# A change to a kernel

A Trainium2 kernel in raw Bass. Each change is traced through the code before it is run; then its result is given, and at the end why.

## The reference

~~~python
import numpy as np
import jax
import jax.numpy as jnp
def _softmax(x, axis=-1):
    return jax.nn.softmax(x, axis=axis)
def _gelu(x):
    return jax.nn.gelu(x, approximate=True)
def _silu(x):
    return jax.nn.silu(x)
def _sigmoid(x):
    return jax.nn.sigmoid(x)
def _layernorm(x, axis=-1, eps=1e-05):
    m = jnp.mean(x, axis=axis, keepdims=True)
    v = jnp.var(x, axis=axis, keepdims=True)
    return (x - m) / jnp.sqrt(v + eps)
def _scatter_add(tgt, idx, src, axis=0):
    return tgt.at[idx].add(src)
def _segment_sum(src, seg, n):
    return jax.ops.segment_sum(src, seg, n)
kernel_name = 'mk_adj_preln_d1_adj_r2_3937d6'
def setup_inputs(seed: int=0):
    np.random.seed(seed)
    _w = jnp.asarray
    def _rec_inputs():
        import jax
        import jax.numpy as jnp
        _gk = jax.random.key(seed)
        x = 7.22e-05 + 1 * jax.random.normal(jax.random.fold_in(_gk, 1), (8, 2048, 128), jnp.float32)
        _a = jax.random.bernoulli(jax.random.fold_in(_gk, 2), 0.000976562, (2048, 2048))
        _a = jnp.logical_or(_a, jnp.swapaxes(_a, -1, -2))
        _a = jnp.logical_or(_a, jnp.eye(2048, dtype=bool))
        _af = _a.astype(jnp.float32)
        _af = _af * jax.random.uniform(jax.random.fold_in(_gk, 3), (2048, 2048), jnp.float32, 0.05, 0.119748)
        adj = _af
        return (x, adj)
    x, adj = _rec_inputs()
    def _L0_gnn_setup():
        import jax, jax.numpy as jnp
        import numpy as np
        B, N, F_IN, F_OUT = (8, 2048, 128, 128)
        key = jax.random.key(seed)
        k1, k2, k3 = jax.random.split(key, 3)
        H = jax.random.normal(k1, (B, N, F_IN), dtype=jnp.float32)
        W = jax.random.normal(k2, (F_IN, F_OUT), dtype=jnp.float32) * (1.0 / np.sqrt(F_IN))
        A = jax.random.normal(k3, (N, N), dtype=jnp.float32) * (1.414 * np.sqrt(2.0 / (N + N)))
        return {'H': H, 'W': W, 'A': A}
    _L0_gnn_all = _L0_gnn_setup()
    _L0_gnn_in = {k: v for k, v in _L0_gnn_all.items() if k in ('W',)}
    del _L0_gnn_all
    return {'x': x, 'adj': adj, 'L0_gnn_W': _L0_gnn_in['W']}
def reference(x, adj, L0_gnn_W):
    import jax
    import jax.numpy as jnp
    def _L0_gnn_ref(H, W, A):
        import jax, jax.numpy as jnp
        import numpy as np
        B, N, F_IN, F_OUT = (8, 2048, 128, 128)
        HW = jnp.einsum('bnf,fo->bno', H, W)
        A_norm = jax.nn.relu((A + A.T) * 0.5)
        D = jnp.sum(A_norm, axis=1)
        D_safe = jnp.where(D > 0, D, 1.0)
        d_inv_sqrt = jnp.where(D > 0, D_safe ** (-0.5), 0.0)
        DAD = d_inv_sqrt[:, None] * A_norm * d_inv_sqrt[None, :]
        L_norm = jnp.eye(N, dtype=H.dtype) - DAD
        out = jnp.einsum('nm,bmo->bno', L_norm, HW)
        return jax.nn.relu(out)
    h = jnp.maximum(_layernorm(x, axis=-1), 0.0)
    x = x + _L0_gnn_ref(h, L0_gnn_W, adj)
    return x
_drawn_inputs = setup_inputs
def setup_inputs(seed=0):
    import zlib
    import numpy as np
    out = dict(_drawn_inputs(seed))
    spreads = {}
    factors = {}
    for name, (base, spread) in spreads.items():
        noise = np.random.default_rng([zlib.crc32(name.encode()), seed]).standard_normal(out[name].shape)
        drawn = base * np.exp(spread * noise) if base else spread * noise
        out[name] = jnp.asarray(drawn.astype(out[name].dtype))
    for name, factor in factors.items():
        out[name] = (out[name] * factor).astype(out[name].dtype)
    return out
~~~

## The kernel

This version passes the check below. Parts that the changes do not touch are left out, as marked.

~~~python
from contextlib import ExitStack
import concourse.bass as bass
from concourse import mybir
from concourse.alu_op_type import AluOpType as ALU
F32 = mybir.dt.float32
F16 = mybir.dt.float16
U32 = mybir.dt.uint32
ACT = mybir.ActivationFunctionType
AX_X = mybir.AxisListType.X
P = 128
GRP = 4
WIDE = GRP * P
# ... lines 13 to 15 left out
G_SCALE = 2.0 ** -16
# ... lines 17 to 19 left out
LN_SLOTS = 4
LN_OPS = 5
LN_RING = 3
# ... lines 23 to 26 left out
PAIR = 2
# ... lines 28 to 33 left out
TURNS = [(0, 8), (8, 16)]
# ... lines 35 to 45 left out
W_PART_AT = ((4, 3), (6, 3), (7, 4), (8, 4))
ACCS = 6
LAST_W_AT = ((0, 4), (1, 1))
SUMS = 3
POOL_UNITS = (2, 4)
EARLY = 4
LATE_H = (7, 9, 12, 14)
# ... lines 53 to 55 left out
H_EARLY = [-8, -7, -6, -6]
FORM_SLOTS = 4
PLAIN_ACCS = 4
def gnn_layer(nc, x, adj, w, out):
    B, N, F = x.shape
    T = N // P
    G = T // GRP
    QUARTERS = B // PAIR
    UNITS = T // PAIR
    HALF = T // 2
    PLAIN = QUARTERS * G // 2
    SLOTS = T * PLAIN
    PLAIN_TILES = PLAIN * PAIR
    TILES = 2 * PLAIN_TILES
# ... lines 70 to 78 left out
    done = {p: min(p + 1, len(steps) - 1) for p in pairs}
# ... lines 80 to 88 left out
    x_step = [0, 0, 0, 0]
    stat_slot = [-10, -10, -10, -10, -1, 0, 1, 2]
    h_slot = H_EARLY + list(LATE_H)
    h_slot += [19, 21, 24, 26, 29, 31, 34, 38]
    h_slot += [41, 44, 48, 51, 54, 57, 60, 63] + [69, 74, 79, 84, 89, 93, 98, 102]
    stat_slot += [max(h_slot[UNITS + k - k % LN_BATCH] - STAT_AHEAD, 0) + k % LN_BATCH for k in range(3 * UNITS)]
    pair_slot = {stat_slot[u]: u // LN_BATCH for u in range(EARLY + LN_BATCH - 1, QUARTERS * UNITS, LN_BATCH)}
# ... lines 96 to 98 left out
    for u in range(QUARTERS * UNITS):
        h_at.setdefault(h_slot[u], []).append(u)
        stat_at.setdefault(stat_slot[u], []).append(u)
    assert [u for slot in sorted(h_at) for u in h_at[slot]] == list(range(QUARTERS * UNITS))
    assert [u for slot in sorted(stat_at) for u in stat_at[slot]] == list(range(QUARTERS * UNITS))
    stage_rows = [(g, i) for i0, i1 in TURNS for g in range(2) for i in range(i0, i1)]
    stage_rows += [(tau // T, tau % T) for tau in range(2 * T, SLOTS)]
    def tiles_at(tau, at):
        ends = [2 * T - (TURNS[-1][1] - TURNS[-1][0])] + [T * (s + 1) for s in range(1, PLAIN - 1)]
        return [PAIR * s + at.index(tau - end) for s, end in enumerate(ends) if tau - end in at]
    def tile_of(e):
        if e < PLAIN_TILES:
            s, b = e // PAIR, e % PAIR
            return PAIR * (s // 2) + b, s % 2
# ... lines 113 to 122 stand in the diff
            return ctx.enter_context(nc.sbuf_tensor(name, shape, dt))
        def sem(name):
            return ctx.enter_context(nc.semaphore(name))
        S = sb("S", [P, T, N])
        L16 = S[:].bitcast(F16)
        hbuf = sb("hbuf", [P, QUARTERS * UNITS, 2, WIDE], F16)
        spare = sb("spare", [P, SPARES, WIDE], F16)
        g16 = sb("g16", [P, 2, 2, WIDE], F16)
        res = sb("res", [P, 2, WIDE])
        sums = sb("sums", [P, SUMS, WIDE])
        dsv = sb("dsv", [P, 2, WIDE])
        work = sb("work", [P, FORM_SLOTS, WIDE])
        form16 = work[:].bitcast(F16)
        ident = sb("ident", [P, P])
        w16 = sb("w16", [P, 2, P], F16)
        svec = sb("svec", [P, P])
        stats = sb("stats", [P, LN_SLOTS, GRP, 6])
# ... lines 140 to 150 left out
        deg_part = work[:, 0, 0:T * G].rearrange("p (t c) -> p t c", t=T)
        ps = ctx.enter_context(nc.psum_tensor("ps", [P, 8, WIDE], F32))
        p1_v, w_u = (work[:, i, :] for i in (2, 3))
        pair_buf = work[:, 0:2, :]
# ... lines 155 to 165 stand in the diff
        piece_at = {(row_tiles[i], g): t for t, (g, i) in enumerate(stage_rows[:STEPS])}
        def piece_of(t):
            if t < STEPS:
                return row_tiles[stage_rows[t][1]], stage_rows[t][0]
# ... lines 170 to 173 left out
        def upper(t):
            mt, g = piece_of(t)
            return L16[:, mt, (2 * g + 1) * WIDE:(2 * g + 2) * WIDE]
        def l_hi(t):
            return spare[:, t, :] if t < SPARES else upper(t - SPARES)
        def l_lo(t):
            mt, g = piece_of(t)
            return L16[:, mt, 2 * g * WIDE:(2 * g + 1) * WIDE]
        def s_piece(t):
            mt, g = piece_of(t)
            return S[:, mt, g * WIDE:(g + 1) * WIDE]
# ... lines 185 to 187 left out
        def back_lo(f, i):
            mt, g = back_at[f]
            return L16[:, mt + i, 2 * g * WIDE:(2 * g + 1) * WIDE]
        def back_hi(f, i):
            mt, g = back_at[f]
# ... lines 193 to 201 left out
        def a_home(q, a, part, p):
            if q == 0 or a == 1 and q < 3:
                half = a if q == 0 else 2 - q
                c0 = half * 2 * P
                if part == 0 and p == UNITS // 2 - 1:
                    return spare[:, 0:2, c0:c0 + 2 * P]
                u = HALF + 2 * p
                c0 += WIDE if part == 0 else 0
                return L16[:, u:u + 2, c0:c0 + 2 * P]
            home, half = {(1, 0): (0, 0), (2, 0): (1, 0), (3, 0): (2, 0), (3, 1): (0, 1)}[q, a]
            u = UNITS * home + 2 * p
            return hbuf[:, u:u + 2, part, half * 2 * P:(half + 1) * 2 * P]
        def a_operand(q, k, i):
            if k in (1, 2, 4):
                at = {1: 0, 2: 2, 4: 3}[k] * P
                return [hbuf[:, q * UNITS + i, part, at:at + P] for part in range(2)]
            a, c = {7: (0, 0), 5: (0, 1), 3: (1, 0), 6: (1, 1)}[k]
            return [a_home(q, a, part, i // 2)[:, i % 2, c * P:(c + 1) * P] for part in range(2)]
# ... lines 220 to 226 stand in the diff
        out_half = [sem(f"out_half{h}") for h in range(2)]
        ident_zero = sem("ident_zero")
        ident_ready = sem("ident_ready")
# ... lines 230 to 249 left out
        h_hi_ready = sem("h_hi_ready")
        h_lo_pool = sem("h_lo_pool")
        h_lo_ready = sem("h_lo_ready")
# ... lines 253 to 257 left out
        g_hi_ready = sem("g_hi_ready")
# ... lines 259 to 280 left out
        c21_ready = sem("c21_ready")
        rstd_ready = sem("rstd_ready")
        xn2_ready = sem("xn2_ready")
        sum_ready = sem("sum_ready")
# ... lines 285 to 291 stand in the diff
            if u < EARLY:
                eng.wait_ge(xn_ready, u + 1)
            else:
                eng.wait_ge(xn2_ready, u - EARLY + 1)
        def wait_h_lo(eng, count):
            first, last = POOL_UNITS
            if first < count <= last:
                eng.wait_ge(h_lo_pool, count - first)
            else:
                eng.wait_ge(h_lo_ready, count if count <= first else count - (last - first))
        def acc_bank(e):
            if e < PLAIN_TILES:
                return e % PLAIN_ACCS
            q, c = (e - PLAIN_TILES) // 4, (e - PLAIN_TILES) % 4
            return part_bank(q, [2, 3, 7, 4][c])
# ... lines 307 to 310 left out
        def wait_sum(eng, e):
            if e < PLAIN_TILES:
                eng.wait_ge(acc_done, e + 1)
            else:
                q, c = (e - PLAIN_TILES) // 4, (e - PLAIN_TILES) % 4
                eng.wait_ge([c11_ready, c12_ready, c22_ready, c21_ready][c], q + 1)
        def wait_spilled(eng):
            for s in t_out:
                eng.wait_ge(s, 16 * 3 * HALF // FORM_SLOTS)
# ... lines 320 to 324 left out
        def w_at(r, i):
# ... lines 326 to 328 left out
            tiles = [PLAIN_TILES + 4 * q + W_PART_AT.index((k, i))] if (k, i) in W_PART_AT else []
            if q and (k + len(ORDER), i) in W_PART_AT:
                tiles.append(PLAIN_TILES + 4 * (q - 1) + W_PART_AT.index((k + len(ORDER), i)))
            return tiles
# ... lines 333 to 340 left out
        def last_acc(h):
            cols = slice(h * WIDE // 2, (h + 1) * WIDE // 2)
            return ps[:, (part_at(QUARTERS - 1, 4) + h) % ACCS, cols], cols
        def last_prod(h):
            cols = slice(h * WIDE // 2, (h + 1) * WIDE // 2)
            return ps[:, 6 + (TILES - 1) % 2 if h == 0 else (PARTS + 1) % ACCS, cols], cols
        def dsv_slot(e):
            g = tile_of(e)[1]
            return g % 2, g + 1
# ... lines 350 to 369 stand in the diff
                    k1 = GRP if whole else k0 + GRP // 2
                    sp.dma_start(S[:, GRP * i + k0:GRP * i + k1, j * WIDE:(j + 1) * WIDE],
                                 adj_v[i][:, k0:k1, j * WIDE:(j + 1) * WIDE]).then_inc(done, 16)
            for s, (i, j) in enumerate(steps):
                load_adj(i, j)
                if s == 0:
# ... lines 376 to 391 stand in the diff
            def spill_form(n):
                sp.wait_ge(t_hi_ready, n + 1)
                sp.wait_ge(t_lo_ready, n + 1)
                sp.dma_start(t_forms[n % 3, n // 3], form16[:, n % FORM_SLOTS, :]).then_inc(t_out[n % FORM_SLOTS], 16)
            def reload_form(f):
                wait_spilled(sp)
                mt, g = back_at[f]
                lo, hi = slice(2 * g * WIDE, (2 * g + 1) * WIDE), slice((2 * g + 1) * WIDE, (2 * g + 2) * WIDE)
                back = t_forms[f].rearrange("i p (h c) -> h p i c", h=2)
                own = HALF - SPARES if f == 2 else HALF
                sp.dma_start(L16[:, mt:mt + own, hi], back[0, :, 0:own]).then_inc(t_in[f], 16)
                if own < HALF:
                    sp.dma_start(L16[:, T - SPARES:T, WIDE:2 * WIDE], back[0, :, own:HALF]).then_inc(t_in[f], 16)
                sp.dma_start(L16[:, mt:mt + HALF, lo], back[1]).then_inc(t_in[f], 16)
            def result(e):
                store_sums(e)
                if e + SUMS < TILES:
                    sp.wait_ge(out_done[e % SUMS], 16 * (e // SUMS + 1))
                    load_sums(e + SUMS)
            for k in range(UNITS):
                reload_x(k)
            for tau in range(SLOTS):
                for k in range(UNITS, 2 * UNITS):
                    if h_slot[k] == tau:
                        reload_x(k)
                for e in tiles_at(tau, STORE_AT):
                    result(e)
                for i in range(HALF):
                    for f in range(3):
                        if form_slot[i] + FORM_OUT[f] == tau:
                            spill_form(3 * i + f)
            sp.wait_ge(acc_done, PLAIN_TILES)
            reload_form(1)
            reload_form(0)
            reload_form(2)
# ... lines 427 to 435 stand in the diff
            for s in range(SUMS):
                sp.wait_ge(out_done[s], 16 * ((TILES - 2 - s) // SUMS + 1))
            for h in range(2):
                sp.wait_ge(out_half[h], 16)
        @block.gpsimd
        def _(pool):
            nc.gpsimd.memset(ident[:], 0.0).then_inc(ident_zero, 1)
            nc.gpsimd.memset(mhalf[:], -0.5).then_inc(ident_zero, 1)
            pool.wait_ge(ident_zero, 2)
            nc.gpsimd.affine_select(out=ident[:], in_=ident[:], compare_op=ALU.not_equal, fill=1.0, base=0,
                                    pattern=[[-1, P]], channel_multiplier=1).then_inc(ident_ready, 1)
            def normalise(first):
                k = first // LN_BATCH
                slot = first % LN_SLOTS
                neg_mean, v, y, t = (lnt[:, k % LN_RING, i, :] for i in range(4))
                mean_e, m2_e, mean_o, m2_o = (stats[:, slot:slot + LN_BATCH, :, i].rearrange("p u b -> p (u b)")
# ... lines 452 to 454 left out
                if first >= EARLY + LN_RING * LN_BATCH:
                    pool.wait_ge(xn2_ready, first - (LN_RING - 1) * LN_BATCH - EARLY)
                nc.gpsimd.tensor_tensor(t, mean_e, mean_o, ALU.subtract).then_inc(ln_halves, 1)
                nc.gpsimd.tensor_tensor(neg_mean, mean_e, mean_o, ALU.add).then_inc(ln_halves, 1)
                nc.gpsimd.tensor_tensor(v, m2_e, m2_o, ALU.add).then_inc(ln_halves, 1)
                pool.wait_ge(ln_halves, 6 * k + 1)
                nc.gpsimd.tensor_tensor(t, t, t, ALU.mult).then_inc(ln_halves, 1)
                pool.wait_ge(ln_halves, 6 * k + 2)
                nc.gpsimd.tensor_scalar(neg_mean, neg_mean, -0.5, 0.0, ALU.mult, ALU.add).then_inc(ln_halves, 1)
                pool.wait_ge(ln_halves, 6 * k + 4)
                nc.gpsimd.tensor_scalar(t, t, 0.25 * F, EPS * F, ALU.mult, ALU.add).then_inc(ln_halves, 1)
                pool.wait_ge(ln_halves, 6 * k + 6)
                nc.gpsimd.tensor_tensor(v, v, t, ALU.add).then_inc(ln_v_ready, 1)
# ... lines 468 to 470 left out
                nc.gpsimd.tensor_tensor(t, v, y, ALU.mult).then_inc(ln_chain, 1)
                pool.wait_ge(ln_chain, at + 2)
                nc.gpsimd.tensor_tensor(t, t, y, ALU.mult).then_inc(ln_chain, 1)
                pool.wait_ge(ln_chain, at + 3)
                nc.gpsimd.tensor_scalar(t, t, -0.5 * RSTD_SCALE, 1.5 * RSTD_SCALE, ALU.mult, ALU.add).then_inc(ln_chain, 1)
                pool.wait_ge(ln_chain, at + 4)
                nc.gpsimd.tensor_tensor(y, y, t, ALU.mult).then_inc(ln_chain, 1)
                pool.wait_ge(ln_chain, at + 5)
                if first >= EARLY:
                    nc.gpsimd.tensor_tensor(neg_mean, neg_mean, y, ALU.mult).then_inc(rstd_ready, 1)
                    return
# ... lines 482 to 488 stand in the diff
                        continue
                    pool.wait_ge(xn_raw, u - POOL_UNITS[0] + 1)
                    nc.gpsimd.tensor_scalar(xn_buf(u), xn_buf(u), 0.0, None, ALU.max).then_inc(xn_ready, 1)
            def scale_rows(g):
                if g >= 2:
                    pool.wait_ge(prod_taken, PLAIN_TILES - PAIR * (4 - g) + PAIR)
                nc.gpsimd.tensor_tensor(
# ... lines 496 to 498 left out
                    ALU.mult).then_inc(dsv_ready, 1)
            def add_x(e):
                pool.wait_ge(prod_taken, e + 1)
                pool.wait_ge(sums_in[e % SUMS], 16 * (e // SUMS + 1))
                nc.gpsimd.tensor_tensor(sums[:, e % SUMS, :], res[:, e % 2, :], sums[:, e % SUMS, :],
# ... lines 504 to 510 stand in the diff
                    split_h_lo(v)
            for tau in range(SLOTS):
                if tau in DSV_AT:
# ... lines 514 to 525 left out
        def _(act):
            act.wait_ge(ident_ready, 1)
            nc.scalar.activation(gmax[:, 3:4], ident[:, 0:1], ACT.Sqrt)
            def relu_s(s, k):
# ... lines 530 to 532 left out
                piece = S[:, n, i * WIDE:(i + 1) * WIDE]
                nc.scalar.activation(piece, piece, ACT.Relu, accum_out=deg_part[:, n, i:i + 1]).then_inc(s_ready, 1)
            def take_mirror(s, k):
# ... lines 536 to 538 left out
                nc.scalar.activation(S[:, r, j * WIDE:(j + 1) * WIDE], ps[:, 4 + k, :], ACT.Copy,
                                     accum_out=deg_part[:, r, j:j + 1]).then_inc(m_taken_act, 1)
            def normalise(u):
                k = u // LN_BATCH
                neg_mean, y = (lnt[:, k % LN_RING, i, :] for i in (0, 2))
                act.wait_ge(rstd_ready, k - EARLY // LN_BATCH + 1)
                last = [v for v in range(EARLY, u) if xn_bank(v) == xn_bank(u)][-1:]
                if last:
# ... lines 547 to 558 stand in the diff
                mt, g = piece_of(t)
                if mt // GRP == g:
                    act.wait_ge(s_diag, mt + 1)
                if t >= T3_FROM:
                    act.wait_ge(t3_ready, t - T3_FROM + 1)
                    nc.scalar.activation(l_hi(t), s_piece(t), ACT.Copy).then_inc(l_hi_ready, 1)
                else:
                    cols = slice(0, WIDE // 2 if t == 0 else WIDE)
                    nc.scalar.activation(l_hi(t)[:, cols], s_piece(t)[:, cols], ACT.Copy,
                                         scale=dneg[:, mt:mt + 1]).then_inc(l_hi_ready, 1)
            def scale_b12(i):
                b12 = s_piece(chain_of("T3", i))
                nc.scalar.activation(b12, b12, ACT.Copy, scale=dneg[:, i:i + 1]).then_inc(b12_ready, 1)
            def split_t_hi(n):
# ... lines 573 to 575 left out
                nc.scalar.activation(form16[:, n % FORM_SLOTS, 0:WIDE], ps[:, T_BANK, :], ACT.Copy).then_inc(t_hi_ready, 1)
            def split_pair_hi(n):
                q, p = n // (UNITS // 2), n % (UNITS // 2)
# ... lines 579 to 581 left out
                else:
                    act.wait_ge(acc_done, PLAIN_TILES - PAIR)
                for a in range(2):
                    last = nc.scalar.activation(a_home(q, a, 0, p), pair_buf[:, :, 2 * a * P:2 * (a + 1) * P], ACT.Copy)
                last.then_inc(s_hi_ready, 1)
            def copy_p1(q):
# ... lines 588 to 590 left out
                else:
                    wait_spilled(act)
                nc.scalar.activation(p1_v, summed(q, 1), ACT.Copy).then_inc(p1_copied, 1)
            def split_g_hi(e):
# ... lines 595 to 601 stand in the diff
                    relu_s(s, k)
                    for p in mirrors_at[s]:
                        if k not in DVE_MIRRORS[pairs.index(p)]:
                            take_mirror(p, k)
# ... lines 606 to 645 left out
                        split_l_hi(T3_FROM + 2 * r + i)
                if pair_in(r) is not None:
                    split_pair_hi(pair_in(r))
            for h in range(2):
# ... lines 650 to 656 stand in the diff
                if b0 == 0:
                    wait_x(dve, u)
# ... lines 659 to 670 stand in the diff
                alone = i < j or s == len(steps) - 1 and k < GRP // 2
                dve.wait_ge(a_turned, GRP * s + (k + 1 if alone else GRP))
                piece = S[:, GRP * j + k, i * WIDE:(i + 1) * WIDE]
                nc.vector.tensor_tensor(piece, ps[:, k, :], piece, ALU.add).then_inc(a_added, 1)
            def take_mirror(s, k):
                i, j = steps[s]
                r = GRP * i + k
                dve.wait_ge(m_turned, GRP * pairs.index(s) + k + 1)
# ... lines 679 to 685 stand in the diff
                nc.vector.tensor_scalar(l_hi(0)[:, WIDE // 2:WIDE], s_piece(0)[:, WIDE // 2:WIDE], dneg[:, mt:mt + 1], None,
                                        ALU.mult).then_inc(first_hi_ready, 1)
            def split_l_lo(t):
                dve.wait_ge(l_hi_ready, t + 1)
                if t == 0:
                    dve.wait_ge(first_hi_ready, 1)
                if t >= T3_FROM:
                    nc.vector.tensor_tensor(l_lo(t), s_piece(t), l_hi(t), ALU.subtract).then_inc(l_lo_ready, 1)
                else:
                    mt = piece_of(t)[0]
                    nc.vector.scalar_tensor_tensor(l_lo(t), s_piece(t), dneg[:, mt:mt + 1], l_hi(t), ALU.mult,
                                                   ALU.subtract).then_inc(l_lo_ready, 1)
            def form_t(n):
                i, f = n // 3, n % 3
                t = ps[:, T_BANK, :]
                if n:
                    dve.wait_ge(t_lo_ready, n)
                if f == 0:
                    dve.wait_ge(b12_ready, i + 1)
                    nc.vector.scalar_tensor_tensor(t, s_piece(chain_of("B11", i)), npos[:, i:i + 1],
                                                   s_piece(chain_of("T3", i)), ALU.mult, ALU.add).then_inc(t_ready, 1)
                else:
                    mt = i + HALF
                    nc.vector.scalar_tensor_tensor(t, s_piece(chain_of(["B22", "B21"][f - 1], i)), dneg[:, mt:mt + 1], t,
                                                   ALU.mult, ALU.subtract).then_inc(t_ready, 1)
            def third_form(i):
                mt = i + HALF
                dve.wait_ge(t_ready, 3 * i + 1)
                b12 = s_piece(chain_of("T3", i))
                nc.vector.scalar_tensor_tensor(b12, s_piece(chain_of("B22", i)), dneg[:, mt:mt + 1], b12, ALU.mult,
                                               ALU.subtract).then_inc(t3_ready, 1)
            def split_t_lo(n):
                dve.wait_ge(t_hi_ready, n + 1)
                nc.vector.tensor_tensor(form16[:, n % FORM_SLOTS, WIDE:2 * WIDE], ps[:, T_BANK, :],
                                        form16[:, n % FORM_SLOTS, 0:WIDE], ALU.subtract).then_inc(t_lo_ready, 1)
            def combine_pair(n):
                q, p = n // (UNITS // 2), n % (UNITS // 2)
                u = q * UNITS + 2 * p
                wait_h_lo(dve, UNITS * QUARTERS)
# ... lines 725 to 728 left out
                nc.vector.tensor_tensor(pair_buf, hbuf[:, u:u + 2, 0, :], hbuf[:, u:u + 2, 1, :], ALU.add).then_inc(s_chain, 1)
# ... lines 730 to 732 left out
                nc.vector.tensor_tensor(s3, a11, a21, ALU.subtract).then_inc(s_chain, 1)
                dve.wait_ge(s_chain, 5 * n + 2)
                nc.vector.tensor_tensor(s1, a21, a22, ALU.add).then_inc(s_chain, 1)
                dve.wait_ge(s_chain, 5 * n + 3)
                nc.vector.tensor_tensor(s2, a22, s3, ALU.subtract).then_inc(s_chain, 1)
                dve.wait_ge(s_chain, 5 * n + 4)
                nc.vector.tensor_tensor(s4, a12, s2, ALU.subtract).then_inc(s_chain, 1)
            def split_pair_lo(n):
                q, p = n // (UNITS // 2), n % (UNITS // 2)
                dve.wait_ge(s_hi_ready, n + 1)
                for a in range(2):
                    last = nc.vector.tensor_tensor(a_home(q, a, 1, p), pair_buf[:, :, 2 * a * P:2 * (a + 1) * P],
                                                   a_home(q, a, 0, p), ALU.subtract)
                last.then_inc(s_lo_ready, 1)
            def sum_c11(q):
                dve.wait_ge(p1_copied, q + 1)
                dve.wait_ge(part_done, part_at(q, 2) + 1)
                nc.vector.tensor_tensor(summed(q, 2), summed(q, 2), p1_v, ALU.add).then_inc(c11_ready, 1)
            def sum_w(q):
                dve.wait_ge(part_done, part_at(q, 6) + 1)
                if q:
                    dve.wait_ge(c21_ready, q)
                nc.vector.tensor_tensor(w_u, summed(q, 6), p1_v, ALU.add).then_inc(w_ready, 1)
            def sum_c12(q):
                dve.wait_ge(part_done, part_at(q, 5) + 1)
                dve.wait_ge(w_ready, q + 1)
                nc.vector.tensor_tensor(p1_v, summed(q, 5), w_u, ALU.add).then_inc(v_ready, 1)
                dve.wait_ge(v_ready, q + 1)
                nc.vector.tensor_tensor(summed(q, 3), summed(q, 3), p1_v, ALU.add).then_inc(c12_ready, 1)
            def sum_c22(q):
                dve.wait_ge(part_done, part_at(q, 7) + 1)
                nc.vector.tensor_tensor(w_u, summed(q, 7), w_u, ALU.add).then_inc(u_ready, 1)
                dve.wait_ge(u_ready, q + 1)
                nc.vector.tensor_tensor(summed(q, 7), summed(q, 7), p1_v, ALU.add).then_inc(c22_ready, 1)
            def sum_c21(q):
                dve.wait_ge(part_done, len(ORDER) * (q + 1))
                dve.wait_ge(u_ready, q + 1)
                nc.vector.tensor_tensor(summed(q, 4), summed(q, 4), w_u, ALU.add).then_inc(c21_ready, 1)
            def sum_last(h):
# ... lines 772 to 783 stand in the diff
                slot, count = dsv_slot(TILES - 1)
                dve.wait_ge(prod_done, TILES + h)
                dve.wait_ge(dsv_ready, count)
                nc.vector.tensor_tensor(prod, prod, dsv[:, slot, cols], ALU.mult).then_inc(prod_scaled, 1)
            def finish_last(h):
                prod, cols = last_prod(h)
                to = sums[:, (TILES - 1) % SUMS, cols]
                dve.wait_ge(sums_in[(TILES - 1) % SUMS], 16 * ((TILES - 1) // SUMS + 1))
                dve.wait_ge(prod_scaled, TILES - PLAIN_TILES + h)
# ... lines 793 to 799 stand in the diff
                slot, count = dsv_slot(e)
                dve.wait_ge(dsv_ready, count)
                if e >= 2:
                    dve.wait_ge(sum_ready, e - 1)
                nc.vector.scalar_tensor_tensor(res[:, e % 2, :], ps[:, 6 + e % 2, :], 0.0, dsv[:, slot, :],
                                               ALU.max, ALU.mult).then_inc(prod_taken, 1)
            def finish_product(e):
# ... lines 807 to 810 left out
                dve.wait_ge(sums_in[e % SUMS], 16 * (e // SUMS + 1))
                prod = ps[:, 6 + e % 2, :]
                nc.vector.tensor_tensor(prod, prod, dsv[:, slot, :], ALU.mult).then_inc(prod_scaled, 1)
                dve.wait_ge(prod_scaled, e - PLAIN_TILES + 1)
                nc.vector.scalar_tensor_tensor(sums[:, e % SUMS, :], prod, 0.0, sums[:, e % SUMS, :], ALU.max,
                                               ALU.add).then_inc(sum_ready, 1)
            nc.vector.memset(ones, 1.0).then_inc(w_chain, 1)
            dve.wait_ge(w_in, 16)
            nc.vector.scalar_tensor_tensor(w_abs, w_raw, -1.0, w_raw, ALU.mult, ALU.max).then_inc(w_chain, 1)
            dve.wait_ge(w_summed, 1)
            nc.vector.tensor_scalar(w_sum, ps[:, 6, 0:P], 1e-30, None, ALU.max).then_inc(w_chain, 1)
# ... lines 822 to 828 left out
            nc.vector.scalar_tensor_tensor(w_sb, w_raw, W_SCALE, w_inv, ALU.mult, ALU.mult).then_inc(w_chain, 1)
# ... lines 830 to 832 left out
            nc.vector.tensor_tensor(w16[:, 1, :], w_sb, w16[:, 0, :], ALU.subtract).then_inc(w_chain, 1)
# ... lines 834 to 845 left out
            top, scale, unscale = (gmax[:, i:i + 1] for i in range(3))
# ... lines 847 to 851 left out
            nc.vector.scalar_tensor_tensor(dsafe[:], D, 0.0, D, ALU.is_le, ALU.add).then_inc(deg_safe, 1)
            dve.wait_ge(deg_safe, 1)
            nc.vector.reduce_max(top, dsafe[:], AX_X).then_inc(max_ready, 1)
            nc.vector.tensor_scalar(dminus[:], dsafe[:], -1.0, None, ALU.mult).then_inc(deg_chain, 1)
# ... lines 856 to 858 left out
            nc.vector.scalar_tensor_tensor(t, y, -0.5, y, ALU.mult, ALU.mult).then_inc(deg_chain, 1)
            dve.wait_ge(max_turned, 1)
            nc.vector.reduce_max(top, ps[:, 4, 0:P], AX_X).then_inc(deg_chain, 1)
            dve.wait_ge(deg_chain, 4)
            nc.vector.tensor_tensor(t, t, dsafe[:], ALU.mult).then_inc(deg_chain, 1)
# ... lines 864 to 948 left out
            finish_product(TILES - 2)
# ... lines 950 to 957 left out
        def _(pe):
            pe.wait_ge(w_chain, 2)
            nc.tensor.matmul(ps[:, 6, 0:P], ones, w_abs, start=True, stop=True).then_inc(w_summed, 1)
            pe.wait_ge(ident_ready, 1)
            def turn_adj(s, k):
                i, j = steps[s]
                n = GRP * j + k
# ... lines 965 to 971 stand in the diff
                for half in range(2):
                    if half:
                        pe.wait_ge(adj_half, 16)
                    for k in range(GRP):
                        if half == 0:
# ... lines 977 to 983 stand in the diff
            def keep_warm(s):
                if s == FRONT_STEPS[0]:
                    pe.wait_ge(w_chain, 8)
                pe.wait_ge(a_added, GRP * s + 1)
                for i in range(FRONT_TURNS):
                    nc.tensor.matmul(ps[:, 0, 0:2 * P], w16[:, 0, :], w16[:].rearrange("p c f -> p (c f)"), start=True, stop=True)
            def turn_mirror(s, k):
                i, j = steps[s]
                r, p = GRP * i + k, pairs.index(s)
                if p:
                    if k in DVE_MIRRORS[p - 1]:
                        pe.wait_ge(m_taken_dve, by_dve(pairs[p - 1], k))
# ... lines 996 to 1002 stand in the diff
                if i < j:
                    pe.wait_ge(adj_in[j][i], 16)
                if s < len(steps) - 1:
# ... lines 1006 to 1015 left out
            def keep_busy(bank, turns):
                for i in range(turns):
                    nc.tensor.matmul(ps[:, bank, :], hbuf[:, 0, 0, 0:P], hbuf[:, 0, 0, :], start=True, stop=True)
            pe.wait_ge(a_added, GRP * (len(steps) - 1) + 1)
            pe.wait_ge(h_hi_ready, 1)
            keep_busy(0, IDLE_TURNS[0])
            pe.wait_ge(max_ready, 1)
            nc.tensor.transpose(ps[:, 4, 0:P], gmax[:, 0:1].to_broadcast([P, P]), ident[:]).then_inc(max_turned, 1)
            keep_busy(0, IDLE_TURNS[1])
            def products(s, i):
                q, g = s // 2, s % 2
                mt = row_tiles[i]
# ... lines 1028 to 1035 left out
                for b in range(PAIR):
# ... lines 1037 to 1039 left out
                    acc, at = ps[:, acc_bank(e), :], (mt // UNITS * PAIR + b) * P
# ... lines 1041 to 1044 left out
                for b in range(PAIR):
                    acc, at = ps[:, acc_bank(PAIR * s + b), :], (mt // UNITS * PAIR + b) * P
                    last = nc.tensor.matmul(acc, hbuf[:, u, 0, at:at + P], l_lo(t), start=False, stop=(i == T - 1))
                    if i == T - 1:
                        last.then_inc(acc_done, 1)
            def part(q, k, i):
                starts, ends = i == 0, i == HALF - 1
                a_hi, a_lo = a_operand(q, k, i)
                b_hi, b_lo = b_operand(k, i)
                acc = ps[:, part_bank(q, k), :]
                nc.tensor.matmul(acc, a_hi, b_hi, start=starts, stop=False)
                nc.tensor.matmul(acc, a_hi, b_lo, start=False, stop=False)
                last = nc.tensor.matmul(acc, a_lo, b_hi, start=False, stop=ends)
                if ends:
                    last.then_inc(part_done, 1)
            def wait_part(q, k):
# ... lines 1061 to 1065 left out
                elif r == XN_BANK:
                    wait_h_lo(pe, UNITS * QUARTERS)
# ... lines 1068 to 1078 left out
            def multiply_w(e):
# ... lines 1080 to 1084 left out
                for i in range(GRP):
                    acc, cols = ps[:, 6 + e % 2, i * P:(i + 1) * P], slice(i * P, (i + 1) * P)
                    nc.tensor.matmul(acc, g16[:, e % 2, 0, cols], w16[:, 0, :], start=True, stop=False)
                    nc.tensor.matmul(acc, g16[:, e % 2, 0, cols], w16[:, 1, :], start=False, stop=False)
                    last = nc.tensor.matmul(acc, g16[:, e % 2, 1, cols], w16[:, 0, :], start=False, stop=True)
                last.then_inc(prod_done, 1)
            for tau in range(SLOTS):
                products(*stage_rows[tau])
                for e in tiles_at(tau, W_AT):
                    multiply_w(e)
            def last_part(h, i):
                starts, ends = i == 0, i == HALF - 1
# ... lines 1097 to 1105 stand in the diff
                pe.wait_ge(g_hi_ready, TILES + h)
                if h == 0:
                    pe.wait_ge(sum_ready, TILES - 2)
                e, (prod, _) = TILES - 1, last_prod(h)
                for i in range(GRP // 2):
                    acc, cols = prod[:, i * P:(i + 1) * P], slice((h * GRP // 2 + i) * P, (h * GRP // 2 + i + 1) * P)
                    nc.tensor.matmul(acc, g16[:, e % 2, 0, cols], w16[:, 0, :], start=True, stop=False)
                    nc.tensor.matmul(acc, g16[:, e % 2, 0, cols], w16[:, 1, :], start=False, stop=False)
                    if i == 0:
                        pe.wait_ge(g_lo_ready, TILES + h)
                    last = nc.tensor.matmul(acc, g16[:, e % 2, 1, cols], w16[:, 0, :], start=False, stop=True)
                last.then_inc(prod_done, 1)
            for r in range(PARTS - 1):
                q, k = r // len(ORDER), r % len(ORDER)
                wait_part(q, ORDER[k])
                for i in range(HALF):
                    if ORDER[k] in (3, 5, 6, 7) and i % 2 == 0:
                        pe.wait_ge(s_lo_ready, UNITS // 2 * q + i // 2 + 1)
                    if q == 0 and ORDER[k] == 7:
                        pe.wait_ge(l_lo_ready, T3_FROM + i + 1)
                    part(q, ORDER[k], i)
# ... lines 1127 to 1153 left out
~~~

## The check

Each version is built for the chip and then run in the instruction-level simulator with its race detector on. The run must end, and the outputs must be finite and agree with the reference within bounds. A version can fail by a data race, a semaphore race, a deadlock, NaN or inf, wrong values, a read of memory that it has not written, or a refusal by the build. The simulator fills memory that was never written with NaN and refuses most reads of bytes that still belong to an earlier tile. The race detector takes semaphore waits and drains, with what follows from them, as order. Queue order serves between TensorE's matmuls and transposes, except in the row-tile case below; on another engine it does not order a compute instruction's write after an earlier compute instruction's read, whatever the distance. It also counts as data races, when nothing orders them, two engines on one PSUM bank and 32-partition quadrant, reads included; two matmuls from different row tiles of one tiling mode into one bank and quadrant; and two Pool instructions in which different Q7 cores both read or both write the same 16 partitions, the cores being counted from each operand's start partition. A wait on an engine's compute instruction covers its earlier compute instructions. Most reads of SBUF or PSUM bytes last written under another tensor's name are refused, padding included.

## Change 1, to the kernel above

~~~diff
--- before.py
+++ after.py
@@ -113,10 +113,21 @@
         q, c = (e - PLAIN_TILES) // 4, (e - PLAIN_TILES) % 4
         b, j = [(0, 0), (0, 1), (1, 1), (1, 0)][c]
         return PAIR * q + b, 2 + j
-    x_v = x.rearrange("(h b) (i u p) f -> h u i p b f", b=PAIR, i=PAIR, p=P)
-    x_rows = x.rearrange("b (g i p) f -> b g p i f", i=GRP, p=P)
-    out_rows = out.rearrange("b (g i p) f -> b g p i f", i=GRP, p=P)
-    adj_v = adj.rearrange("(i k p) m -> i p k m", k=GRP, p=P)
+    x_v = x.rearrange("(h b) (i v p k) f -> h v k i p b f", b=PAIR, i=PAIR, p=P, k=GRP)
+    x_fours = x.rearrange("(h b) (i v p k) f -> h v i p b (k f)", b=PAIR, i=PAIR, p=P, k=GRP)
+    x_rows = x.rearrange("b (g p i) f -> b g p (i f)", i=GRP, p=P)
+    out_rows = out.rearrange("b (g p i) f -> b g p (i f)", i=GRP, p=P)
+    adj_v = adj.rearrange("(i p k) m -> i p k m", k=GRP, p=P)
+    def tile_cols(n):
+        return slice(WIDE * (n // GRP) + n % GRP, WIDE * (n // GRP + 1), GRP)
+    def by_tiles(cols, tiles=GRP):
+        return cols.rearrange("p (c k) -> p k c", c=P, k=tiles)
+    def tiled(cols, tiles=GRP):
+        return cols.rearrange("p (k c) -> p k c", c=P, k=tiles)
+    def half_cols(cols, h):
+        return cols.rearrange("p (c h k) -> p h c k", h=2, k=GRP // 2)[:, h]
+    def half_flat(cols):
+        return cols.rearrange("p (c k) -> p c k", k=GRP // 2)
     t_forms = nc.dram_tensor("t_forms", (3, HALF, P, 2 * WIDE), F16, kind="Internal").ap()
     with ExitStack() as ctx:
         def sb(name, shape, dt=F32):
@@ -155,11 +166,17 @@
         def summed(q, k):
             return ps[:, part_bank(q, k), :]
         T_BANK, XN_BANK = 4, 5
-        def x_buf(u, b0=0, b1=GRP):
-            home = hbuf[:, u + 2 * UNITS if u < 2 * UNITS else u].rearrange("p c w -> p (c w)").bitcast(F32)
-            return home[:, b0 * P:b1 * P]
-        def xn_buf(u, b0=0, b1=GRP):
-            return x_buf(u, b0, b1) if u < EARLY else ps[:, xn_bank(u), b0 * P:b1 * P]
+        def x_four(v):
+            u = 2 * UNITS + GRP * v
+            return hbuf[:, u:u + GRP].rearrange("p u c w -> p (u c w)").bitcast(F32)
+        def x_buf(u):
+            if u < 2 * UNITS:
+                return x_four(u // GRP).rearrange("p (q k f) -> p q k f", k=GRP, f=P)[:, :, u % GRP, :]
+            return hbuf[:, u].rearrange("p c w -> p (c w)").bitcast(F32).rearrange("p (q f) -> p q f", f=P)
+        def xn_buf(u):
+            return x_buf(u) if u < EARLY else ps[:, xn_bank(u), :].rearrange("p (q f) -> p q f", f=P)
+        def h_buf(u, part):
+            return hbuf[:, u, part, :].rearrange("p (q f) -> p q f", f=P)
         def xn_bank(u):
             return T_BANK if u % 2 and h_slot[u] < form_slot[0] else XN_BANK
         row_tiles = [8, 9, 10, 11, 0, 1, 2, 3, 12, 13, 4, 5, 6, 7, 14, 15]
@@ -220,7 +237,7 @@
         adj_in = [[sem(f"adj_in{i}_{j}") for j in range(G)] for i in range(G)]
         adj_half = sem("adj_half")
         w_in = sem("w_in")
-        x_in = [sem(f"x_in{u}") for u in range(2 * UNITS)]
+        x_in = [sem(f"x_in{v}") for v in range(2 * UNITS // GRP)]
         x2_in = [sem(f"x2_in{s}") for s in range(4)]
         sums_in = [sem(f"sums_in{s}") for s in range(SUMS)]
         out_done = [sem(f"out_done{s}") for s in range(SUMS)]
@@ -285,7 +302,7 @@
         prod_scaled = sem("prod_scaled")
         def wait_x(eng, u):
             if u < 2 * UNITS:
-                eng.wait_ge(x_in[u], 16 * PAIR)
+                eng.wait_ge(x_in[u // GRP], 16 * PAIR)
             else:
                 eng.wait_ge(x2_in[u % 4], 16 * PAIR * ((u - 2 * UNITS) // 4 + 1))
         def wait_xn(eng, u):
@@ -350,20 +367,21 @@
         block = ctx.enter_context(nc.Block())
         @block.sync
         def _(sp):
+            def load_four(v):
+                for i in range(PAIR):
+                    half = x_four(v)[:, PAIR * i * WIDE:PAIR * (i + 1) * WIDE].rearrange("p (b f) -> p b f", b=PAIR)
+                    sp.dma_start(half, x_fours[GRP * v // UNITS, v % (UNITS // GRP), i]).then_inc(x_in[v], 16)
             def load_x(u):
-                done = x_in[u] if u < 2 * UNITS else x2_in[u % 4]
                 for i in range(PAIR):
-                    sp.dma_start(x_buf(u, PAIR * i, PAIR * (i + 1)).rearrange("p (b f) -> p b f", b=PAIR),
-                                 x_v[u // UNITS, u % UNITS, i]).then_inc(done, 16)
+                    sp.dma_start(x_buf(u)[:, PAIR * i:PAIR * (i + 1)],
+                                 x_v[u // UNITS, u % UNITS // GRP, u % GRP, i]).then_inc(x2_in[u % 4], 16)
             def load_sums(e):
                 b, g = tile_of(e)
-                sp.dma_start(sums[:, e % SUMS, :].rearrange("p (i f) -> p i f", i=GRP),
-                             x_rows[b, g]).then_inc(sums_in[e % SUMS], 16)
+                sp.dma_start(sums[:, e % SUMS, :], x_rows[b, g]).then_inc(sums_in[e % SUMS], 16)
             def store_sums(e):
                 b, g = tile_of(e)
                 sp.wait_ge(sum_ready, e + 1)
-                sp.dma_start(out_rows[b, g],
-                             sums[:, e % SUMS, :].rearrange("p (i f) -> p i f", i=GRP)).then_inc(out_done[e % SUMS], 16)
+                sp.dma_start(out_rows[b, g], sums[:, e % SUMS, :]).then_inc(out_done[e % SUMS], 16)
             def load_adj(i, j):
                 whole = (i, j) != steps[-1]
                 for k0, done in [(0, adj_in[i][j])] if whole else [(0, adj_in[i][j]), (GRP // 2, adj_half)]:
@@ -376,16 +394,16 @@
                     sp.dma_start(w_raw, w).then_inc(w_in, 16)
                 if i < j:
                     load_adj(j, i)
-                for u in range(EARLY):
-                    if x_step[u] == s:
-                        load_x(u)
-            for u in range(EARLY, 2 * UNITS):
-                load_x(u)
+                for v in range(EARLY // GRP):
+                    if x_step[GRP * v] == s:
+                        load_four(v)
+            for v in range(EARLY // GRP, 2 * UNITS // GRP):
+                load_four(v)
             for e in range(SUMS):
                 load_sums(e)
             def reload_x(k):
-                sp.wait_ge(h_hi_ready, k + 1)
-                wait_h_lo(sp, k + 1)
+                sp.wait_ge(h_hi_ready, k // GRP * GRP + GRP)
+                wait_h_lo(sp, k // GRP * GRP + GRP)
                 if k >= 4:
                     sp.wait_ge(x2_in[k % 4], 16 * PAIR * (k // 4))
                 load_x(2 * UNITS + k)
@@ -427,9 +445,9 @@
             for e in range(PLAIN_TILES - PAIR, TILES - 1):
                 result(e)
             b, g = tile_of(TILES - 1)
-            last_sums = sums[:, (TILES - 1) % SUMS, :].rearrange("p (i f) -> p i f", i=GRP)
+            last_sums = sums[:, (TILES - 1) % SUMS, :]
             for h in range(2):
-                rows = slice(h * GRP // 2, (h + 1) * GRP // 2)
+                rows = slice(h * WIDE // 2, (h + 1) * WIDE // 2)
                 sp.wait_ge(sum_ready, TILES + h)
                 sp.dma_start(out_rows[b, g][:, rows],
                              last_sums[:, rows]).then_inc(out_half[h], 16)
@@ -482,7 +500,7 @@
                 for u in range(first, first + LN_BATCH):
                     for b in range(GRP):
                         c = (u - first) * GRP + b
-                        last = nc.gpsimd.tensor_scalar(xn_buf(u, b, b + 1), x_buf(u, b, b + 1), neg_mean[:, c:c + 1],
+                        last = nc.gpsimd.tensor_scalar(xn_buf(u)[:, b], x_buf(u)[:, b], neg_mean[:, c:c + 1],
                                                        y[:, c:c + 1], ALU.add, ALU.mult)
                     last.then_inc(xn_raw if POOL_UNITS[0] <= u < POOL_UNITS[1] else xn_ready, 1)
                     if not POOL_UNITS[0] <= u < POOL_UNITS[1]:
@@ -504,7 +522,7 @@
                                         ALU.add).then_inc(sum_ready, 1)
             def split_h_lo(u):
                 pool.wait_ge(h_hi_ready, u + 1)
-                nc.gpsimd.tensor_tensor(hbuf[:, u, 1, :], xn_buf(u), hbuf[:, u, 0, :], ALU.subtract).then_inc(h_lo_pool, 1)
+                nc.gpsimd.tensor_tensor(h_buf(u, 1), xn_buf(u), h_buf(u, 0), ALU.subtract).then_inc(h_lo_pool, 1)
             for u in range(0, EARLY, LN_BATCH):
                 normalise(u)
                 for v in EARLY_LO.get(u, []):
@@ -547,12 +565,12 @@
                     wait_h_lo(act, last[0] + 1)
                 for b in range(GRP):
                     c = u % LN_BATCH * GRP + b
-                    last = nc.scalar.activation(xn_buf(u, b, b + 1), x_buf(u, b, b + 1), ACT.Relu,
+                    last = nc.scalar.activation(xn_buf(u)[:, b], x_buf(u)[:, b], ACT.Relu,
                                                 bias=neg_mean[:, c:c + 1], scale=y[:, c:c + 1])
                 last.then_inc(xn2_ready, 1)
             def split_h_hi(u):
                 wait_xn(act, u)
-                nc.scalar.activation(hbuf[:, u, 0, :], xn_buf(u), ACT.Relu).then_inc(h_hi_ready, 1)
+                nc.scalar.activation(h_buf(u, 0), xn_buf(u), ACT.Relu).then_inc(h_hi_ready, 1)
             def split_l_hi(t):
                 if t >= SPARES:
                     act.wait_ge(l_lo_ready, t - SPARES + 1)
@@ -595,7 +613,7 @@
                 wait_sum(act, e)
                 if e >= 2:
                     act.wait_ge(prod_done, e - 1)
-                nc.scalar.activation(g16[:, e % 2, 0, :], ps[:, acc_bank(e), :], ACT.Copy,
+                nc.scalar.activation(tiled(g16[:, e % 2, 0, :]), by_tiles(ps[:, acc_bank(e), :]), ACT.Copy,
                                      scale=G_SCALE).then_inc(g_hi_ready, 1)
             for s in range(len(steps)):
                 for k in range(GRP):
@@ -650,7 +668,8 @@
                 acc, cols = last_acc(h)
                 act.wait_ge(c21_ready, QUARTERS + h)
                 act.wait_ge(prod_done, TILES - 2)
-                nc.scalar.activation(g16[:, (TILES - 1) % 2, 0, cols], acc, ACT.Copy, scale=G_SCALE).then_inc(g_hi_ready, 1)
+                nc.scalar.activation(tiled(g16[:, (TILES - 1) % 2, 0, cols], GRP // 2), by_tiles(acc, GRP // 2), ACT.Copy,
+                                     scale=G_SCALE).then_inc(g_hi_ready, 1)
         @block.vector
         def _(dve):
             def statistics(u, b0=0, b1=GRP):
@@ -659,12 +678,12 @@
                     if u >= LN_SLOTS:
                         dve.wait_ge(ln_v_ready, (u - LN_SLOTS) // LN_BATCH + 1)
                 for b in range(b0, b1):
-                    last = nc.vector.bn_stats(stats[:, u % LN_SLOTS, b, :], x_buf(u, b, b + 1))
+                    last = nc.vector.bn_stats(stats[:, u % LN_SLOTS, b, :], x_buf(u)[:, b])
                 if b1 == GRP:
                     last.then_inc(stats_ready, 1)
             def split_h_lo(u):
                 dve.wait_ge(h_hi_ready, u + 1)
-                nc.vector.scalar_tensor_tensor(hbuf[:, u, 1, :], xn_buf(u), 0.0, hbuf[:, u, 0, :], ALU.max,
+                nc.vector.scalar_tensor_tensor(h_buf(u, 1), xn_buf(u), 0.0, h_buf(u, 0), ALU.max,
                                                ALU.subtract).then_inc(h_lo_ready, 1)
             def add_transposed(s, k):
                 i, j = steps[s]
@@ -679,7 +698,7 @@
                 nc.vector.tensor_scalar(S[:, r, j * WIDE:(j + 1) * WIDE], ps[:, 4 + k, :], 0.0, None, ALU.max, ALU.add,
                                         accum_out=deg_part[:, r, j:j + 1]).then_inc(m_taken_dve, 1)
             def take_diag(mt):
-                d = S[:, mt, mt * P:(mt + 1) * P]
+                d = S[:, mt, tile_cols(mt)]
                 nc.vector.scalar_tensor_tensor(d, ident[:], dminus[:, mt:mt + 1], d, ALU.mult, ALU.add).then_inc(s_diag, 1)
             def split_first_hi():
                 mt = piece_of(0)[0]
@@ -772,12 +791,12 @@
                 dve.wait_ge(part_done, PARTS + h)
                 dve.wait_ge(u_ready, QUARTERS)
                 acc, cols = last_acc(h)
-                nc.vector.tensor_tensor(acc, acc, w_u[:, cols], ALU.add).then_inc(c21_ready, 1)
+                nc.vector.tensor_tensor(half_flat(acc), half_flat(acc), half_cols(w_u, h), ALU.add).then_inc(c21_ready, 1)
             def split_last_lo(h):
                 acc, cols = last_acc(h)
                 dve.wait_ge(g_hi_ready, TILES + h)
-                nc.vector.scalar_tensor_tensor(g16[:, (TILES - 1) % 2, 1, cols], acc, G_SCALE,
-                                               g16[:, (TILES - 1) % 2, 0, cols], ALU.mult,
+                nc.vector.scalar_tensor_tensor(tiled(g16[:, (TILES - 1) % 2, 1, cols], GRP // 2), by_tiles(acc, GRP // 2),
+                                               G_SCALE, tiled(g16[:, (TILES - 1) % 2, 0, cols], GRP // 2), ALU.mult,
                                                ALU.subtract).then_inc(g_lo_ready, 1)
             def scale_last(h):
                 prod, cols = last_prod(h)
@@ -793,7 +812,8 @@
                 nc.vector.scalar_tensor_tensor(to, prod, 0.0, to, ALU.max, ALU.add).then_inc(sum_ready, 1)
             def split_g_lo(e):
                 dve.wait_ge(g_hi_ready, e + 1)
-                nc.vector.scalar_tensor_tensor(g16[:, e % 2, 1, :], ps[:, acc_bank(e), :], G_SCALE, g16[:, e % 2, 0, :],
+                nc.vector.scalar_tensor_tensor(tiled(g16[:, e % 2, 1, :]), by_tiles(ps[:, acc_bank(e), :]), G_SCALE,
+                                               tiled(g16[:, e % 2, 0, :]),
                                                ALU.mult, ALU.subtract).then_inc(g_lo_ready, 1)
             def take_product(e):
                 dve.wait_ge(prod_done, e + 1)
@@ -965,7 +985,7 @@
                 if s:
                     pe.wait_ge(a_added, GRP * (s - 1) + k + 1)
                 for q in range(GRP):
-                    last = nc.tensor.transpose(ps[:, k, q * P:(q + 1) * P], S[:, GRP * i + q, n * P:(n + 1) * P], ident[:])
+                    last = nc.tensor.transpose(ps[:, k, tile_cols(q)], S[:, GRP * i + q, tile_cols(n)], ident[:])
                 last.then_inc(a_turned, 1)
             def turn_last(s):
                 i, j = steps[s]
@@ -977,7 +997,7 @@
                             pe.wait_ge(a_added, GRP * (s - 1) + k + 1)
                         n = GRP * j + k
                         for q in range(half * GRP // 2, (half + 1) * GRP // 2):
-                            last = nc.tensor.transpose(ps[:, k, q * P:(q + 1) * P], S[:, GRP * i + q, n * P:(n + 1) * P],
+                            last = nc.tensor.transpose(ps[:, k, tile_cols(q)], S[:, GRP * i + q, tile_cols(n)],
                                                        ident[:])
                         if half:
                             last.then_inc(a_turned, 1)
@@ -996,7 +1016,7 @@
                     else:
                         pe.wait_ge(m_taken_act, by_act(pairs[p - 1], k))
                 for q in range(GRP):
-                    last = nc.tensor.transpose(ps[:, 4 + k, q * P:(q + 1) * P], S[:, GRP * j + q, r * P:(r + 1) * P], ident[:])
+                    last = nc.tensor.transpose(ps[:, 4 + k, tile_cols(q)], S[:, GRP * j + q, tile_cols(r)], ident[:])
                 last.then_inc(m_turned, 1)
             for s, (i, j) in enumerate(steps):
                 pe.wait_ge(adj_in[i][j], 16)
@@ -1097,9 +1117,9 @@
                 a_hi, a_lo = a_operand(QUARTERS - 1, 4, i)
                 b_hi, b_lo = b_operand(4, i)
                 acc, cols = last_acc(h)
-                nc.tensor.matmul(acc, a_hi, b_hi[:, cols], start=starts, stop=False)
-                nc.tensor.matmul(acc, a_hi, b_lo[:, cols], start=False, stop=False)
-                last = nc.tensor.matmul(acc, a_lo, b_hi[:, cols], start=False, stop=ends)
+                nc.tensor.matmul(acc, a_hi, half_cols(b_hi, h), start=starts, stop=False)
+                nc.tensor.matmul(acc, a_hi, half_cols(b_lo, h), start=False, stop=False)
+                last = nc.tensor.matmul(acc, a_lo, half_cols(b_hi, h), start=False, stop=ends)
                 if ends:
                     last.then_inc(part_done, 1)
             def multiply_last(h):
~~~

### Trace

1. The hunks in order.
 - New DRAM views (`x_v`, `x_fours`, `x_rows`, `out_rows`, `adj_v`) put node 512g+4p+k in row tile 4g+k. Helpers `tile_cols`, `by_tiles`, `tiled`, `half_cols`, `half_flat` are added.
 - `x_buf` of units below 16 becomes a strided view of `x_four`. `xn_buf` and `h_buf` become three-dimensional.
 - `x_in` shrinks from 16 to 4 semaphores, and `wait_x` follows.
 - SP has `load_four`, a new `load_x`, flat sums loads and stores, and coarser waits in `reload_x`. The last store slices 256 columns.
 - Pool and ACT: normalise and split operands.
 - ACT and DVE: g16 is written tile by tile from strided PSUM reads.
 - DVE: statistics, `split_h_lo`, `take_diag`, `sum_last`, `split_last_lo`, `split_g_lo`.
 - PE: strided transposes, and `last_part` with strided moving operands.

2. Node order. B=8 and PAIR=2 give QUARTERS=4; T=16, G=4, UNITS=8. In `x_v` the node is 1024i+512v+4p+k. Unit u uses v=`u % UNITS // GRP` and k=`u % GRP`, so the tile is 8i+4v+k, node 512(2i+v)+4p+k. `adj_v` puts row 512i+4p+k in `S[:, GRP*i+k]`. The contraction `hbuf` against L therefore pairs equal nodes on each partition. Unit 13: v=1, k=1, i=1 gives tile 13, node 1536+4p+1 on both sides. The orders agree.

3. Do the turns put elements in the right columns? `tile_cols(13)` is slice(1537, 2048, 4): 1537, 1541, ... 2045, which is 128 columns. `tile_cols(0)` is 0 to 508. In `turn_adj`, `S[:, 4i+q, tile_cols(4j+k)]` holds A[512i+4r+q, 512j+4c+k]. The output at partition c, column 4r+q, is the transpose entry for row 512j+4c+k, column 512i+(4r+q). That is the piece to which `add_transposed` adds it. `turn_mirror` has the same form. All outputs are fp32, so the paired-slot rule for narrow transposes does not apply. Later first flags clear only bits, and each column is written once. In the last diagonal step, k=0 and k=1 release DVE writes of row tiles 12 and 13 after half 0 has read them; half 1 reads tiles 14 and 15. That order still holds.

4. Diagonal: tile mt has row 512g+4p+k and column 512g+4c+k, equal exactly where p=c. `ident` therefore falls on the right elements. The reader still waits `s_diag >= mt + 1` inside `split_l_hi`. Piece 0 is row tile 8, g=0, so the half split by DVE has no diagonal.

5. The fours. `x_four(0)` covers `hbuf` units 16 to 19, 4·2·512 halves = 2048 fp32. `x_four(3)` covers 28 to 31, the last ones. DMA i fills columns 1024i to 1024i+1023 as (b, k f), and `x_buf` reads (q k f) with q=2i+b. For v=3 the source index is h=12//8=1, v=1, as units 12 to 15 need. Two DMAs give 32, the wait of `16 * PAIR`; every one of the four units waits for the full 32. `x_step[0]=0` issues v=0; v=1..3 follow.

6. In-place use: units 0 to 3 have xn in `x_buf`, at distinct k positions of one four. Each unit's h goes to `hbuf[:, u]`, u below 16, clear of the fours. For u≥16, `x_buf` is its own h location, but xn is in PSUM and h_hi waits for xn2.

7. Reload overwrites bytes of four units at once. `reload_x(0)` writes `hbuf[:, 16]`, which holds all k of q=0 for units 0 to 3. It waits `h_hi_ready >= 4` and `wait_h_lo(sp, 4)`. With POOL_UNITS (2, 4), count 4 satisfies 2<4<=4, so the only low wait is `h_lo_pool >= 2`, units 2 and 3. Is DVE's `split_h_lo(0)` or `split_h_lo(1)`, which reads the same four, still open? Previously the first reloads waited h_lo_ready 1 and 2.

8. The indirect path: H_EARLY is [-8, -7, -6, -6]. With ten steps, slots read as steps give units 0 and 1 at steps 2 and 3, and units 2 and 3 at step 4. ACT runs `relu_s(4, k)` before what follows that step, and relu reads the piece that `add_transposed(4, k)` produced, so it needs a_added. A wait on a DVE instruction covers DVE's earlier ones, unit 1's low split at step 3 included, if DVE follows the same slots. Then h_hi_ready 4 carries the order to SP. DVE's loop and the relu wait are in left-out lines; the printed slot table supports the order but does not show it. This remains the weakest place.

9. Other reload waits: k=4..7 wait h_hi 8 and h_lo_ready 8-2=6; k=8..11 wait 12 and 10; k=12..15 wait 16 and 14. These cover all readers of each four.

10. Can the coarser waits deadlock? `reload_x(8)` is at slot 19 and needs unit 11, slot 26. `reload_x(12)` is at 29 and needs unit 15, slot 38. Units up to 15 use fours already loaded, so they need none of these reloads. Units 16 to 23 use reloads 0 to 7, past soon after slot 14; unit 24 comes at 69. Plain tiles 0 to 2 have their sums preloaded, and tile 3 ends at slot 32 plus its offset; `take_product(3)` asks only sum_ready 2. Spilled forms share SP and a ring of four; `form_slot` is left out. A cycle would need form 4 before slot 38, which no printed line shows.

11. Output side. g16 column 128k+c takes accumulator column 4c+k, so `multiply_w` slice i gives nodes 512g+4c+i on partition c, columns iF. `out_rows` and `x_rows` are (g p i) with (i f) flat: equal. dsv indexed by tile and partition keeps its meaning.

12. Last tile: `half_cols(b, h)` picks 4c+2h+k, 256 columns, and acc column 2c+k holds it. `sum_last` adds w_u with the same pick, both [P,128,2]. `tiled(..., 2)` puts it at 256h+128k+c, the slices that `multiply_last` reads. Moving operand [P,128,2] against output [P,256] has equal counts; the Trainium skill does not say that shapes must match beyond the count. The store of 256h to 256h+255 matches (i f).

13. Legality: VectorE and ScalarE read strided PSUM at element-aligned addresses, each with one PSUM tensor input. Pool touches only SBUF: `split_h_lo` there is for units 2 and 3, whose xn is in SBUF. The g16 writes are fp16 in SBUF. Only speed suffers from the stride.

14. Weighing: the permutation closes in every place. The riskiest access is the write of `reload_x(0)` over the four while DVE may still read units 0 and 1; the chain through a_added and `h_hi_ready >= k // GRP * GRP + GRP` is what closes it. A race there is the first alternative, then an SP cycle over forms. The forecast is a pass with those reservations.

Verdict before the run: it passes the check (chance of passing: 68 in 100).

### Result

The version failed with a data race.

~~~text
RaceCondition: Single-core race (core 0)
WRITE(hbuf) without proper synchronization with prior op READ(hbuf) which is DVE instruction #51, but this WRITE is only synchronized with DVE instructions through #48. The current op is SDMA packets on HWDGE queue of SP (qSPDynamicHW) engines 0,1,2,3,4,5,6,7,8,9,10,11,12,13,14,15 (#29 on engine 0).
Prior Instruction I-1690 : DVE TensorScalarPtr wait:S[h_hi_ready]>=2 out=[dt.float16@hbuf_set+1536:[[32768, 128], [1, 512]]] in=[dt.float32@hbuf_set+8320:[[16384, 128], [512, 4], [1, 128]], 0, dt.float16@hbuf_set+1024:[[32768, 128], [1, 512]]] op0=AluOpType.max reverse0=False op1=AluOpType.subtract reverse1=False apply_transpose=False is_tensor_scalar_addr=False is_scalar_tensor_tensor=True is_tensor_tensor_scan=False negate_second_output=False  update:S[h_lo_ready]++1
Current Instruction I-83 :  SP DMACopy wait:S[h_lo_pool]>=2 out=[dt.float32@hbuf_set+8192:[[16384, 128], [128, 2], [1, 128]]] in=[dt.float32@in_x_dram_set+1048576:[[512, 128], [262144, 2], [1, 128]]] queue=qSPDynamicHW mode=Copy oob_is_err=True cce_op=AluOpType.bypass single_packet=False ant_dge_precooked=True  update:S[x2_in0]+=16
~~~

## Trying a fix

Step 7 posed this hazard; step 8 wrongly dismissed it. I-83 is `reload_x(0)`; DVE #51, waiting `h_hi_ready` 2, is `split_h_lo(1)`, reading from fp32 offset 8320. Waiting `h_lo_pool` 2 leaves DVE ordered through #48 only; `h_lo_ready` 2 must be added.

~~~diff
--- before.py
+++ after.py
@@ -404,4 +404,6 @@
             def reload_x(k):
                 sp.wait_ge(h_hi_ready, k // GRP * GRP + GRP)
+                if k < GRP:
+                    wait_h_lo(sp, POOL_UNITS[0])
                 wait_h_lo(sp, k // GRP * GRP + GRP)
                 if k >= 4:
~~~

Count 2 makes `wait_h_lo` wait for `h_lo_ready` 2, the increment of `split_h_lo(1)`, and the old wait keeps Pool's units 2 and 3. Later fours already wait for DVE counts 6, 10 and 14. Units 0 and 1 need no reload, so the wait closes no cycle. The remaining risk is a hidden fault after the first reload, such as a stall of SP over spilled forms. Chance of passing: 82 in 100.

The patched version passed the check.

The run confirms that `h_lo_ready` 2 supplies the missing order, and the reloads left at their slots caused no deadlock; the patched version was not run on a chip. The patch cures the fault and gives up only the start of the first reload before DVE's low halves of units 0 and 1 are done. For k = 1 to 3 the wait repeats one already met. `wait_h_lo` itself, waiting for both semaphores, is another place.

## Why change 1 failed

A DMA write must be ordered after an earlier DVE read of the same bytes; the check counts semaphore waits and drains, with what follows from them, as order. Before the change, reload k wrote only unit k's own buffer, and its waits at k=0 and k=1 were `h_lo_ready` 1 and 2. The Trainium skill's page "Trainium Architecture — The Big Picture" calls unsynchronised access to the same memory a real hazard: a chip could compute unit 1's low half from newly loaded x.

The trace in hindsight. Step 7 asked the right question. Step 8 answered it with a path through `a_added`, `relu_s(4, k)` and `h_hi_ready`, assuming that DVE issues unit 1's low split before the addition ACT waits for, and admitted that DVE's loop and the relu wait were not printed. The message shows that the order ends short of that split.

The printed lines gave no such order. `split_h_hi` waits only for xn, and `split_h_lo` signals only `h_lo_ready` or `h_lo_pool`. A high-half count does not by itself include the low-half reader.

Step 14 repeated the error by saying that the chain "is what closes it". Step 9 counted the waits of the later fours correctly.

The SP cycle of step 10 was raised only as a possibility. The failing run did not settle it; the patched version leaves the reloads of k = 8 to 15 at their slots and passed, so that cycle does not arise.

To carry over. When a change packs several units' buffers into one block that is later overwritten, list every reader of every unit and evaluate the wait helper at the new count. A helper that switches semaphores by range may drop an earlier engine's readers.
